# A change to a kernel

A Trainium2 kernel in raw Bass. Each change is traced through the code before it is run; then its result is given, and at the end why.

## The inputs

From the reference program:

~~~python
kernel_name = 'mk_dlrm_tower_d1_rec_r8_f7c4b3'
~~~

The reference program's inputs, by name, type and shape:

~~~text
r_dense_t: float32 [2048, 256]
ids: int32 [2048, 26]
tbl_0: float32 [12500, 64]
tbl_1: float32 [1250, 64]
tbl_2: float32 [125000, 64]
tbl_3: float32 [12500, 64]
tbl_4: float32 [1000, 64]
tbl_5: float32 [12500, 64]
tbl_6: float32 [1000, 64]
tbl_7: float32 [12500, 64]
tbl_8: float32 [125000, 64]
tbl_9: float32 [1000, 64]
tbl_10: float32 [1000, 64]
tbl_11: float32 [1000, 64]
tbl_12: float32 [1000, 64]
tbl_13: float32 [125000, 64]
tbl_14: float32 [12500, 64]
tbl_15: float32 [1250, 64]
tbl_16: float32 [1000, 64]
tbl_17: float32 [1250, 64]
tbl_18: float32 [1250, 64]
tbl_19: float32 [12500, 64]
tbl_20: float32 [12500, 64]
tbl_21: float32 [1000, 64]
tbl_22: float32 [12500, 64]
tbl_23: float32 [1000, 64]
tbl_24: float32 [1250, 64]
tbl_25: float32 [1250, 64]
W_top1: float32 [768, 512]
b_top1: float32 [512]
W_top2: float32 [512, 256]
b_top2: float32 [256]
W_top3: float32 [256, 1]
L0_rec_Wd: float32 [128, 256]
L0_rec_gd: float32 [128]
L0_rec_bd: float32 [128]
L0_rec_Ws: float32 [128, 64]
L0_rec_gs: float32 [128]
L0_rec_bs: float32 [128]
L0_rec_Wsi: float32 [32, 26]
L0_rec_gsi: float32 [32]
L0_rec_bsi: float32 [32]
L0_rec_Wl: float32 [512, 528]
L0_rec_gl: float32 [512]
L0_rec_bl: float32 [512]
~~~

## The kernel

This version passes the check below.

~~~python
from contextlib import ExitStack
import numpy as np
import concourse.bass as bass
from concourse import mybir
F32 = mybir.dt.float32
I32 = mybir.dt.int32
ALU = mybir.AluOpType
ACT = mybir.ActivationFunctionType
AX = mybir.AxisListType
P = 128
B = 2048
NS = 26
D = 64
E = 128
PR = 32
MAXD = 512
KEEP = 384
DD = 256
H1, H2 = 512, 256
EPS = 1e-5
UNIT = 128
NU = B // UNIT
BLK = 64
TILES = BLK * NS // P
COLS = 2 * D
SUP = 256
NSUP = B // SUP
GRP = 16
ZC = PR + 2
C0 = 2
CZ = C0 + ZC
SLOTS = 6
SPAN = ((0, 11, 2, 2), (11, 23, 4, 2), (23, 32, 6, 0))
BASE = (0, 22, 70)
QS = 8
KT1 = (KEEP + DD) // P
EB = 3
DB = 4
GROUPS = ((0, 4), (4, 7), (7, 10), (10, 13))
PIECES = ((0, 2), (2, 4), (4, 6))
HALVES = ((0, 2), (2, 4)), ((4, 6), (6, 7)), ((7, 9), (9, 10)), ((10, 12), (12, 13))
WIDE = 1
TILE = PR * WIDE
ROUNDS = ((0, 8),)
NR = len(ROUNDS)
def first_sample(t):
    return P * t // NS
def mix_pieces(h):
    out = []
    for t in range(GRP * NS * h // P, (GRP * NS * (h + 1) - 1) // P + 1):
        lo = max(GRP * h, first_sample(t))
        hi = min(GRP * (h + 1) - 1, (P * t + P - 1) // NS)
        out.append((t, lo, hi - lo + 1))
    return out
TURN_AT, GRAM_AT, SCALE_AT, MIX_AT, PROJ_AT, CHAIN_AT, PROD_AT, ZOUT_AT = 1, 1, 1, 2, 2, 2, 3, 3
XCOL_AT, SUMCOL_AT, MOVE_AT, FLAT_AT, TURNZ_AT, GAINZ_AT = 2, 3, 6, 8, 11, 12
TOP1_AT, TOP2_AT, TOP3_AT = (17, 18, 19), 23, 24
LAST = NSUP - 1
TAIL = 8 * LAST + 7
LAST1_AT, LAST2_AT, LAST3_AT = (TAIL + 5, TAIL + 9), (TAIL + 8, TAIL + 10), (TAIL + 9, TAIL + 11)
RELU1_AT, RELU2_AT = (TAIL + 6, TAIL + 10), (TAIL + 9, TAIL + 11)
STEPS = TAIL + 13
def chunk(s, lag):
    c = s - lag
    return (c // 4, c % 4) if 0 <= c < 4 * NU else None
def unit(s, lag):
    c = s - lag
    return c // 4 if c >= 0 and c % 4 == 0 and c // 4 < NU else None
def sup(s, lag):
    c = s - lag
    return c // 8 if c >= 0 and c % 8 == 0 and c // 8 < NSUP else None
def x_of(s, part):
    if s == part:
        return 0
    i = sup(s, part - 4)
    return i if i else None
def top1_of(s, part):
    if s == TAIL + (2, 2, 3)[part]:
        return LAST - 1
    j = sup(s, TOP1_AT[part])
    return j if j is not None and j < LAST - 1 else None
def top2_of(s):
    if s == TAIL + 4:
        return LAST - 1
    j = sup(s, TOP2_AT)
    return j if j is not None and j < LAST - 1 else None
def top3_of(s):
    if s == TAIL + 6:
        return LAST - 1
    j = sup(s, TOP3_AT)
    return j if j is not None and j < LAST - 1 else None
def col_of(s, lag):
    if s == lag:
        return 0
    u = unit(s, lag - 1)
    return u if u else None
def gains_z_of(s):
    if s == TAIL + 4:
        return NU - 2
    u = unit(s, GAINZ_AT)
    return u if u is not None and u != NU - 2 else None
def half_of(s, steps):
    return steps.index(s) if s in steps else None
def dlrm(nc, x_in, out):
    with ExitStack() as ctx:
        def sb(name, shape, dt=F32):
            return ctx.enter_context(nc.sbuf_tensor(name, shape, dt))
        def ps(name):
            return ctx.enter_context(nc.psum_tensor(name, [P, 512], F32))
        def sem(name):
            return ctx.enter_context(nc.semaphore(name))
        ids = sb("ids", [P, NU * 2 * TILES], I32)
        row0 = sb("row0", [P, 2 * TILES], I32)
        eye = sb("eye", [P, P])
        ones = sb("ones", [P, P])
        epsc = sb("epsc", [P, 1])
        wt2 = sb("wt2", [P, E])
        gsb = sb("gsb", [P, E])
        wc2 = sb("wc2", [P, P])
        gram_w = sb("gram_w", [P, P])
        proj = sb("proj", [P, E])
        mixrows = sb("mixrows", [P, TILES, PR])
        mixmask = sb("mixmask", [P, TILES, 6])
        mix_w = sb("mix_w", [P, TILES, 6, PR])
        cvec = sb("cvec", [P, PR])
        biasc = sb("biasc", [P, PR])
        small = sb("small", [P, 24])
        vecs = sb("vecs", [P, 21])
        gscol, gdcol, bdcol, gpcol, bpcol = (vecs[:, c:c + 1] for c in range(5))
        bscol, growcol = vecs[:, 5:6], vecs[:, 20:21]
        glc, blc = vecs[:, 6:9], vecs[:, 9:12]
        b1c, b2c, w3c = vecs[:, 12:16], vecs[:, 16:18], vecs[:, 18:20]
        gq = sb("gq", [P, SLOTS])
        bq = sb("bq", [P, QS])
        wdt = sb("wdt", [P, 2, E])
        wz = sb("wz", [P, SLOTS, MAXD])
        w1 = sb("w1", [P, KT1, H1])
        w2 = sb("w2", [P, 4, H2])
        sel = sb("sel", [P, 4, P])
        emb = sb("emb", [P, EB, TILES, COLS])
        embt = sb("embt", [P, 2, 512])
        prod = sb("prod", [P, TILES, COLS])
        wsib = prod[:, :, :].rearrange("p t c -> p (t c)")[:, 0:PR * NS].rearrange("p (v n) -> p v n", n=NS)
        var = sb("var", [P, 2 * TILES])
        std = sb("std", [P, 2 * TILES])
        us = sb("us", [P, 2, 512])
        tt = sb("tt", [P, 2, UNIT // WIDE, ZC, WIDE])
        sq = sb("sq", [P, 2 * GRP, PR])
        ssum = sb("ssum", [P, 2, 2 * GRP])
        sstd = sb("sstd", [P, 2, 2 * GRP])
        zbig = sb("zbig", [P, 2, WIDE, CZ, 32])
        wfull = sb("wfull", [P, QS, MAXD])
        zs = sb("zs", [P, 4, SLOTS, 32])
        zr = sb("zr", [P, SLOTS, P])
        zt = sb("zt", [P, 3, SUP])
        h1 = sb("h1", [P, 4, SUP])
        h2 = sb("h2", [P, 2, SUP])
        wx = h1[:, 0:2, :].rearrange("p c b -> p (c b)")
        zn = sb("zn", [P, KEEP])
        part = sb("part", [P, MAXD])
        hst = sb("hst", [P, 6])
        hmv = sb("hmv", [P, 2])
        hstd = sb("hstd", [P, 1])
        hrs = sb("hrs", [P, 1])
        dense = sb("dense", [P, DB, 2, SUP])
        xb = sb("xb", [P, 2, E])
        xs = sb("xs", [P, SUP])
        xsum = sb("xsum", [P, 2, 4, 32])
        xst = sb("xst", [P, 2, 6])
        xmv = sb("xmv", [P, 2, 2])
        xstd = sb("xstd", [P, 2])
        xrs = sb("xrs", [P, 2])
        yrow = sb("yrow", [1, SUP])
        bank_t, bank_g, bank_u = ps("bank_t"), ps("bank_g"), ps("bank_u")
        bank_y = [ps("bank_y0"), ps("bank_y1")]
        bank_z = ps("bank_z")
        bank_h, bank_m = ps("bank_h"), ps("bank_m")
        last_banks = (bank_t, bank_u, bank_y[0], bank_y[1])
        ld_ids, ld_small, ld_late, ld_mlp = sem("ld_ids"), sem("ld_small"), sem("ld_late"), sem("ld_mlp")
        ids_ok = sem("ids_ok")
        emb_in = [[sem(f"emb_in{e}_{c}") for c in range(4)] for e in range(EB)]
        dense_in = [sem(f"dense_in{c}") for c in range(DB)]
        pre_v, pre_p, pre_a = sem("pre_v"), sem("pre_p"), sem("pre_a")
        late_v, late_p, part_ok, ones_ok = sem("late_v"), sem("late_p"), sem("part_ok"), sem("ones_ok")
        turned, embt_ok, grammed, prod_ok = sem("turned"), sem("embt_ok"), sem("grammed"), sem("prod_ok")
        var_ok, vclip_ok, std_ok, rstd_ok, scaled = (
            sem("var_ok"), sem("vclip_ok"), sem("std_ok"), sem("rstd_ok"), sem("scaled"))
        mixed, u_ok, projected = sem("mixed"), sem("u_ok"), sem("projected")
        y_ok, sq_ok, ssum_ok, sstd_ok, srs_ok, t_ok = (
            sem("y_ok"), sem("sq_ok"), sem("ssum_ok"), sem("sstd_ok"), sem("srs_ok"), sem("t_ok"))
        xcol_ok, z_done, zc_ok, sumcol_ok = sem("xcol_ok"), sem("z_done"), sem("zc_ok"), sem("sumcol_ok")
        zs_in, zr_ok = [sem("zs_in0"), sem("zs_in1")], sem("zr_ok")
        flat_done, hst_ok, hmv_ok, hstd_ok, hrs_ok, zn_ok = (
            sem("flat_done"), sem("hst_ok"), sem("hmv_ok"), sem("hstd_ok"), sem("hrs_ok"), sem("zn_ok"))
        znt_done, zt_ok = sem("znt_done"), sem("zt_ok")
        top1_done, h1_ok = sem("top1_done"), sem("h1_ok")
        last_done = sem("last_done")
        top2_done, h2_ok, top3_done, y_out = sem("top2_done"), sem("h2_ok"), sem("top3_done"), sem("y_out")
        x_done, xst_ok, xmv_ok, xstd_ok, xrs_ok, xn_ok, xt_done, xs_ok, sx_done, sx_ok = (
            sem("x_done"), sem("xst_ok"), sem("xmv_ok"), sem("xstd_ok"), sem("xrs_ok"), sem("xn_ok"),
            sem("xt_done"), sem("xs_ok"), sem("sx_done"), sem("sx_ok"))
        stored = sem("stored")
        N_SMALL = 9
        N_LATE = 6
        def after(eng, s, value):
            if value > 0:
                eng.wait_ge(s, value)
        def rows_from(b, j, part):
            v0, v1, rows, col = SPAN[part]
            low = TILE * (j // WIDE) + j % WIDE + WIDE * v0
            return zbig[low:low + WIDE * (v1 - v0 - 1) + 1:WIDE, b, j % WIDE, col:col + SLOTS * rows, :]
        def rows_to(j, part):
            v0, v1, rows, col = SPAN[part]
            return zs[BASE[part]:BASE[part] + (v1 - v0) * rows, j]
        block = ctx.enter_context(nc.Block())
        @block.gpsimd
        def _(pool):
            pool.wait_ge(ids_ok, 1)
            for u in range(NU):
                e = u % EB
                for c in range(4):
                    after(pool, mixed, 4 * (u - EB) + min(c + 2, 4))
                    after(pool, turned, 4 * u + c - 2)
                    for part, (t0, t1) in enumerate(HALVES[c]):
                        if part == 1:
                            after(pool, z_done, NR * (4 * u + c - 5) + 1)
                        for t in range(t0, t1):
                            for a in range(2):
                                col = 2 * TILES * u + 2 * t + a
                                pool.indirect_dma_start(
                                    emb[:, e, t, D * a:D * a + D], None, x_in["tables"],
                                    bass.IndirectOffsetOnAxis(ap=ids[:, col:col + 1], axis=0),
                                ).then_inc(emb_in[e][c], 16)
        @block.sync
        def _(sp):
            def load_dense(i):
                after(sp, top1_done, 2 * (i - DB) + 2)
                sp.dma_start(dense[:, i % DB, :, :], x_in["dense"][:, :, SUP * i:SUP * i + SUP]
                             ).then_inc(dense_in[i % DB], 16)
            sp.dma_start(ids[:, :], x_in["ids"]).then_inc(ld_ids, 16)
            sp.dma_start(row0[:, :], x_in["row0"]).then_inc(ld_ids, 16)
            sp.dma_start(wt2[0:D, :], x_in["wst"]).then_inc(ld_small, 16)
            sp.dma_start(wt2[D:P, :], x_in["wst"]).then_inc(ld_small, 16)
            sp.dma_start(eye[:, :], x_in["eye"]).then_inc(ld_small, 16)
            sp.dma_start(gsb[:, :], x_in["gs"].partition_broadcast(P)).then_inc(ld_small, 16)
            sp.dma_start(vecs[:, :], x_in["vecs"]).then_inc(ld_small, 16)
            sp.dma_start(wdt[:, :, :], x_in["wdt"]).then_inc(ld_small, 16)
            sp.dma_start(mixrows[:, :, :], x_in["mixrows"]).then_inc(ld_small, 16)
            sp.dma_start(mixmask[:, :, :], x_in["mixmask"]).then_inc(ld_small, 16)
            sp.dma_start(wsib, x_in["wsi"].partition_broadcast(P)).then_inc(ld_small, 16)
            load_dense(0)
            sp.dma_start(wfull[:, :, :], x_in["wfull"]).then_inc(ld_late, 16)
            sp.dma_start(bq[:, :], x_in["bq"]).then_inc(ld_late, 16)
            sp.dma_start(wz[:, :, :], x_in["wrows"]).then_inc(ld_late, 16)
            sp.dma_start(gq[:, :], x_in["gq"]).then_inc(ld_late, 16)
            sp.dma_start(wx, x_in["wx"]).then_inc(ld_late, 16)
            sp.dma_start(sel[:, :, :], x_in["sel"]).then_inc(ld_late, 16)
            for i in range(1, DB):
                load_dense(i)
            sp.dma_start(w1[:, :, :], x_in["w1"]).then_inc(ld_mlp, 16)
            sp.dma_start(w2[:, :, :], x_in["w2"]).then_inc(ld_mlp, 16)
            def move_products(u):
                sp.wait_ge(zc_ok, 4 * NR * (u + 1))
                sp.wait_ge(sumcol_ok, u + 1)
                after(sp, zr_ok, u)
                for j in range(4 if u < NU - 1 else 2):
                    for part in range(3):
                        sp.dma_start(rows_to(j, part), rows_from(u % 2, j, part)).then_inc(zs_in[u % 2], 16)
            for s in range(STEPS):
                u = unit(s, MOVE_AT)
                if u is not None:
                    move_products(u)
                i = sup(s, TOP2_AT)
                if i is not None and i + DB < NSUP:
                    load_dense(i + DB)
            sp.wait_ge(stored, 16 * NSUP)
        @block.tensor
        def _(pe):
            pe.wait_ge(pre_v, 3)
            pe.transpose(bank_t[:, 0:P], wt2[:, :], eye[:, :]).then_inc(pre_p, 1)
            pe.wait_ge(pre_a, 1)
            pe.matmul(bank_u[:, 0:D], wc2[:, :], wc2[:, 0:D], start=True, stop=True).then_inc(pre_p, 1)
            pe.wait_ge(pre_a, 3)
            def turn(u, k):
                e, (t0, t1) = u % EB, GROUPS[k]
                pe.wait_ge(emb_in[e][k], 16 * 2 * (t1 - t0) * (u // EB + 1))
                after(pe, embt_ok, 4 * u + k)
                for t in range(t0, t1):
                    mm = pe.transpose(bank_t[:, P * (t - t0):P * (t - t0) + P], emb[:, e, t, :], eye[:, :])
                mm.then_inc(turned, 1)
            def gram(u, k):
                t0, t1 = GROUPS[k]
                pe.wait_ge(embt_ok, 4 * u + k + 1)
                after(pe, scaled, 4 * u + k)
                for t in range(t0, t1):
                    o = P * (t - t0)
                    mm = pe.matmul(bank_g[:, o:o + P], embt[:, k % 2, o:o + P], gram_w[:, :],
                                   start=True, stop=True)
                mm.then_inc(grammed, 1)
            def mix(u, h):
                e = u % EB
                pieces = mix_pieces(h)
                if u == 0 and h == 0:
                    pe.wait_ge(pre_v, 9)
                pe.wait_ge(scaled, 4 * u + h + 1)
                after(pe, u_ok, 4 * u + h)
                for c, (t, lo, cnt) in enumerate(pieces):
                    o = PR * (lo - GRP * h)
                    w0 = PR * (lo - first_sample(t))
                    mm = pe.matmul(
                        bank_u[:, o:o + PR * cnt], emb[:, e, t, :],
                        mix_w[:, t, :, :].rearrange("p s v -> p (s v)")[:, w0:w0 + PR * cnt],
                        start=(c == 0), stop=(c == len(pieces) - 1), skip_group_check=True)
                mm.then_inc(mixed, 1)
            def project(u, h):
                pe.wait_ge(u_ok, 4 * u + h + 1)
                after(pe, y_ok, 2 * (4 * u + h))
                for a in range(2):
                    q = slice(D * a, D * a + D)
                    mm = pe.matmul(bank_y[a][:, :], proj[q, :], us[q, h % 2, :], start=True, stop=True)
                mm.then_inc(projected, 1)
            def products(u, h, i):
                if i == 0:
                    pe.wait_ge(t_ok, 4 * u + h + 1)
                    pe.wait_ge(xcol_ok, u + 1)
                after(pe, zc_ok, NR * (4 * u + h) + i)
                g0, g1 = ROUNDS[i]
                for g in range(g0, g1):
                    for q in range(4 // WIDE):
                        o = ZC * WIDE * (g - g0)
                        some = tt[:, u % 2, 4 // WIDE * (8 * h + g) + q, :, :].rearrange("p c w -> p (c w)")
                        mm = pe.matmul(bank_z[TILE * q:TILE * q + TILE, o:o + ZC * WIDE],
                                       some[:, C0 * WIDE:ZC * WIDE], some, start=True, stop=True)
                mm.then_inc(z_done, 1)
            def flat(u, piece):
                s0, s1 = PIECES[piece]
                if piece == 0:
                    pe.wait_ge(zr_ok, u + 1)
                    after(pe, zt_ok, u)
                    if u == 0:
                        pe.wait_ge(late_v, 7)
                for s in range(s0, s1):
                    mm = pe.matmul(bank_h[:, :], zr[:, s, :], wz[:, s, :],
                                   start=(s == 0), stop=(s == SLOTS - 1))
                if s1 == SLOTS:
                    mm.then_inc(flat_done, 1)
            def turn_z(u):
                pe.wait_ge(zn_ok, u + 1)
                for c in range(3):
                    mm = pe.transpose(bank_h[:, P * c:P * c + P], zn[:, P * c:P * c + P], eye[:, :])
                mm.then_inc(znt_done, 1)
            def top1(j, piece):
                if piece == 0:
                    pe.wait_ge(zt_ok, 2 * j + 2)
                    pe.wait_ge(sx_ok, min(j + 3, NSUP))
                    after(pe, y_out, j)
                    if j == 0:
                        pe.wait_ge(ld_mlp, 32)
                if piece == 2:
                    pe.wait_ge(h1_ok, 2 * j + 1)
                for c in ((0,), (1,), (2, 3))[piece]:
                    for t in (3, 4, 0, 1, 2):
                        rhs = zt[:, t, :] if t < 3 else dense[:, j % DB, t - 3, :]
                        mm = pe.matmul(bank_m[:, SUP * (c % 2):SUP * (c % 2) + SUP],
                                       w1[:, t, P * c:P * c + P], rhs, start=(t == 3), stop=(t == 2))
                if piece > 0:
                    mm.then_inc(top1_done, 1)
            def open_last():
                pe.wait_ge(y_ok, 8 * NU)
                for c in range(4):
                    for t in (3, 4):
                        pe.matmul(last_banks[c][:, 0:UNIT], w1[:, t, P * c:P * c + P],
                                  dense[:, LAST % DB, t - 3, UNIT:2 * UNIT], start=(t == 3), stop=False)
            def last1(a):
                cols = slice(UNIT * a, UNIT * a + UNIT)
                pe.wait_ge(zt_ok, NU - 1 + a)
                if a == 0:
                    pe.wait_ge(scaled, 4 * NU)
                for c in range(4):
                    if a == 0:
                        o, first = bank_g[:, UNIT * c:UNIT * c + UNIT], (3, 4)
                    else:
                        o, first = last_banks[c][:, 0:UNIT], ()
                    for t in first + (0, 1, 2):
                        rhs = zt[:, t, cols] if t < 3 else dense[:, LAST % DB, t - 3, cols]
                        mm = pe.matmul(o, w1[:, t, P * c:P * c + P], rhs, start=(t == 3), stop=(t == 2))
                    if a == 1:
                        mm.then_inc(last_done, 1)
                if a == 0:
                    mm.then_inc(top1_done, 1)
            def last2(a):
                cols = slice(UNIT * a, UNIT * a + UNIT)
                pe.wait_ge(h1_ok, 2 * LAST + 1 + a)
                if a == 0:
                    pe.wait_ge(y_out, LAST)
                else:
                    pe.wait_ge(h2_ok, LAST + 1)
                for c in range(2):
                    for t in range(4):
                        mm = pe.matmul(bank_m[:, UNIT * c:UNIT * c + UNIT], w2[:, t, P * c:P * c + P],
                                       h1[:, t, cols], start=(t == 0), stop=(t == 3))
                mm.then_inc(top2_done, 1)
            def last3(a):
                cols = slice(UNIT * a, UNIT * a + UNIT)
                pe.wait_ge(h2_ok, LAST + 1 + a)
                pe.wait_ge(t_ok, 4 * NU)
                pe.wait_ge(zc_ok, 4 * NR * NU)
                for c in range(2):
                    mm = pe.matmul(bank_z[0:1, cols], w3c[:, c:c + 1], h2[:, c, cols],
                                   start=(c == 0), stop=(c == 1))
                mm.then_inc(top3_done, 1)
            def top2(j):
                pe.wait_ge(h1_ok, 2 * j + 2)
                pe.wait_ge(sx_ok, min(j + 4, NSUP))
                after(pe, y_out, j)
                for c in range(2):
                    for t in range(4):
                        mm = pe.matmul(bank_m[:, SUP * c:SUP * c + SUP], w2[:, t, P * c:P * c + P],
                                       h1[:, t, :], start=(t == 0), stop=(t == 3))
                mm.then_inc(top2_done, 1)
            def top3(j):
                pe.wait_ge(h2_ok, j + 1)
                for c in range(2):
                    mm = pe.matmul(bank_m[0:1, 0:SUP], w3c[:, c:c + 1], h2[:, c, :],
                                   start=(c == 0), stop=(c == 1))
                mm.then_inc(top3_done, 1)
            def dense_x(i):
                pe.wait_ge(dense_in[i % DB], 16 * (i // DB + 1))
                after(pe, sx_ok, i)
                after(pe, h1_ok, 2 * (i - 2))
                for a in range(2):
                    for c in range(2):
                        mm = pe.matmul(bank_m[:, E * a:E * a + E], dense[:, i % DB, c, P * a:P * a + P],
                                       wdt[:, c, :], start=(c == 0), stop=(c == 1))
                mm.then_inc(x_done, 1)
            def turn_x(i):
                pe.wait_ge(xn_ok, 2 * i + 2)
                for a in range(2):
                    mm = pe.transpose(bank_m[:, P * a:P * a + P], xb[:, a, :], eye[:, :])
                mm.then_inc(xt_done, 1)
            def sum_x(i):
                pe.wait_ge(xs_ok, i + 1)
                pe.matmul(bank_m[:, SUP:2 * SUP], ones[:, :], xs[:, :], start=True, stop=True
                          ).then_inc(sx_done, 1)
            def late(s):
                if s == 4:
                    pe.wait_ge(late_v, 2)
                    pe.matmul(bank_h[:, :], sel[:, 0, :], part[:, :], start=True, stop=True).then_inc(late_p, 1)
                if s == 5:
                    pe.wait_ge(late_v, 4)
                    pe.matmul(bank_h[:, :], sel[:, 1, :], part[:, :], start=True, stop=True).then_inc(late_p, 1)
                if s == 6:
                    pe.wait_ge(late_v, 5)
                    pe.matmul(bank_h[:, :], sel[:, 2, :], part[:, :], start=True, stop=True).then_inc(late_p, 1)
                if s == 7:
                    pe.wait_ge(late_v, 6)
                    pe.matmul(bank_h[:, :], sel[:, 3, :], wx, start=True, stop=True).then_inc(late_p, 1)
            for s in range(STEPS):
                c = chunk(s, TURN_AT)
                if c:
                    turn(*c)
                c = chunk(s, MIX_AT)
                if c:
                    mix(*c)
                c = chunk(s, GRAM_AT)
                if c:
                    gram(*c)
                c = chunk(s, PROJ_AT)
                if c:
                    project(*c)
                pd = chunk(s, PROD_AT)
                if pd:
                    products(*pd, 0)
                a = half_of(s, LAST1_AT)
                if a is not None:
                    last1(a)
                if s == TAIL + 5:
                    open_last()
                for piece in range(3):
                    j = top1_of(s, piece)
                    if j is not None:
                        top1(j, piece)
                    u = unit(s, FLAT_AT + piece)
                    if u is not None:
                        flat(u, piece)
                j = top3_of(s)
                if j is not None:
                    top3(j)
                j = top2_of(s)
                if j is not None:
                    top2(j)
                a = half_of(s, LAST2_AT)
                if a is not None:
                    last2(a)
                a = half_of(s, LAST3_AT)
                if a is not None:
                    last3(a)
                i = x_of(s, 0)
                if i is not None:
                    dense_x(i)
                i = x_of(s, 1)
                if i is not None:
                    turn_x(i)
                i = x_of(s, 2)
                if i is not None:
                    sum_x(i)
                u = unit(s, TURNZ_AT)
                if u is not None:
                    turn_z(u)
                late(s)
        @block.scalar
        def _(act):
            A = nc.scalar.activation
            act.wait_ge(pre_p, 1)
            act.copy(wc2[:, :], bank_t[:, 0:P]).then_inc(pre_a, 1)
            act.wait_ge(pre_p, 2)
            act.wait_ge(ones_ok, 1)
            act.mul(gram_w[0:D, 0:D], bank_u[0:D, 0:D], 1.0 / E).then_inc(pre_a, 1)
            act.mul(gram_w[D:P, D:P], bank_u[D:P, 0:D], 1.0 / E).then_inc(pre_a, 1)
            def rows_out(u, k):
                act.wait_ge(turned, 4 * u + k + 1)
                after(act, grammed, 4 * u + k - 1)
                w = P * (GROUPS[k][1] - GROUPS[k][0])
                act.copy(embt[:, k % 2, 0:w], bank_t[:, 0:w]).then_inc(embt_ok, 1)
            def root_e(u, k):
                act.wait_ge(vclip_ok, 4 * u + k + 1)
                c = slice(2 * GROUPS[k][0], 2 * GROUPS[k][1])
                A(std[:, c], var[:, c], ACT.Sqrt).then_inc(std_ok, 1)
            def mixed_out(u, h):
                act.wait_ge(mixed, 4 * u + h + 1)
                after(act, projected, 4 * u + h - 1)
                act.copy(us[:, h % 2, :], bank_u[:, :]).then_inc(u_ok, 1)
            def squares(u, h, a):
                act.wait_ge(y_ok, 2 * (4 * u + h) + a + 1)
                if a == 0:
                    after(act, ssum_ok, 4 * u + h)
                n = GRP // WIDE
                q0 = n * (2 * h + a)
                A(sq[:, GRP * a:GRP * a + GRP, :].rearrange("p (q w) v -> p q v w", w=WIDE),
                  tt[:, u % 2, q0:q0 + n, C0:ZC, :], ACT.Square).then_inc(sq_ok, 1)
            def root_s(u, h):
                act.wait_ge(ssum_ok, 4 * u + h + 1)
                A(sstd[:, h % 2, :], ssum[:, h % 2, :], ACT.Sqrt, bias=epsc[:, 0:1], scale=1.0 / PR
                  ).then_inc(sstd_ok, 1)
            def products_out(u, h, i):
                act.wait_ge(z_done, NR * (4 * u + h) + i + 1)
                if h == 0 and i == 0:
                    after(act, zs_in[u % 2], 12 * 16 * (u // 2))
                g0, g1 = ROUNDS[i]
                act.copy(zbig[:, u % 2, :, C0:CZ, 8 * h + g0:8 * h + g1],
                         bank_z[:, 0:ZC * WIDE * (g1 - g0)].rearrange("p (g c w) -> p w c g", c=ZC, w=WIDE)
                         ).then_inc(zc_ok, 1)
            def z_rows(u):
                act.wait_ge(zs_in[u % 2], 12 * 16 * (u // 2 + 1))
                after(act, flat_done, u)
                act.copy(zr[:, :, :].rearrange("p s (j g) -> p s j g", j=4),
                         zs[:, :, :, :].rearrange("p j s g -> p s j g")).then_inc(zr_ok, 1)
            def xcol(u):
                act.wait_ge(xs_ok, u // 2 + 1)
                after(act, z_done, 4 * NR * (u - 1))
                act.copy(tt[:, u % 2, :, 0, :],
                         xs[:, UNIT * (u % 2):UNIT * (u % 2) + UNIT].rearrange("p (q w) -> p q w", w=WIDE)
                         ).then_inc(xcol_ok, 1)
            def place_sum_x(u):
                act.wait_ge(sx_ok, u // 2 + 1)
                after(act, zs_in[u % 2], 12 * 16 * (u // 2))
                for q in range(4 // WIDE):
                    rows = slice(TILE * q, TILE * q + TILE)
                    ins = act.copy(zbig[rows, u % 2, :, 0, :], xsum[rows, u % 2, WIDE * q:WIDE * q + WIDE, :])
                ins.then_inc(sumcol_ok, 1)
            def root_x(i):
                act.wait_ge(xmv_ok, i + 1)
                A(xstd[:, :], xmv[:, :, 1], ACT.Sqrt, bias=epsc[:, 0:1]).then_inc(xstd_ok, 1)
            def gains_x(i):
                act.wait_ge(xt_done, i + 1)
                after(act, sx_done, i)
                after(act, xcol_ok, 2 * i)
                A(xs[:, :].rearrange("p (a g j) -> p a j g", a=2, j=4),
                  bank_m[:, 0:SUP].rearrange("p (a j g) -> p a j g", a=2, j=4),
                  ACT.Identity, scale=gdcol, bias=bdcol).then_inc(xs_ok, 1)
            def sum_x_out(i):
                act.wait_ge(sx_done, i + 1)
                after(act, sumcol_ok, 2 * i)
                act.copy(xsum[:, :, :, :], bank_m[:, SUP:2 * SUP].rearrange("p (a g j) -> p a j g", a=2, j=4)
                         ).then_inc(sx_ok, 1)
            def root_h(u):
                act.wait_ge(hmv_ok, u + 1)
                A(hstd[:, :], hmv[:, 1:2], ACT.Sqrt, bias=epsc[:, 0:1]).then_inc(hstd_ok, 1)
            def gains_z(u):
                act.wait_ge(znt_done, u + 1)
                if u % 2 == 0:
                    after(act, top1_done, u)
                for c in range(3):
                    ins = A(zt[:, c, P * (u % 2):P * (u % 2) + P], bank_h[:, P * c:P * c + P], ACT.Identity,
                            scale=glc[:, c:c + 1], bias=blc[:, c:c + 1])
                ins.then_inc(zt_ok, 1)
            def relu1(j, pair):
                act.wait_ge(top1_done, 2 * j + pair + 1)
                if pair == 0:
                    after(act, top2_done, j)
                for c in (2 * pair, 2 * pair + 1):
                    ins = A(h1[:, c, :], bank_m[:, SUP * (c % 2):SUP * (c % 2) + SUP],
                            ACT.Relu, bias=b1c[:, c:c + 1])
                ins.then_inc(h1_ok, 1)
            def last_relu1(a):
                cols = slice(UNIT * a, UNIT * a + UNIT)
                if a == 0:
                    act.wait_ge(top1_done, 2 * LAST + 1)
                    act.wait_ge(top2_done, LAST)
                for c in range(4):
                    if a == 1:
                        act.wait_ge(last_done, c + 1)
                    o = last_banks[c][:, 0:UNIT] if a else bank_g[:, UNIT * c:UNIT * c + UNIT]
                    ins = A(h1[:, c, cols], o, ACT.Relu, bias=b1c[:, c:c + 1])
                ins.then_inc(h1_ok, 1)
            def last_relu2(a):
                cols = slice(UNIT * a, UNIT * a + UNIT)
                act.wait_ge(top2_done, LAST + 1 + a)
                act.wait_ge(top3_done, LAST)
                for c in range(2):
                    ins = A(h2[:, c, cols], bank_m[:, UNIT * c:UNIT * c + UNIT], ACT.Relu, bias=b2c[:, c:c + 1])
                ins.then_inc(h2_ok, 1)
            def last_store():
                act.wait_ge(top3_done, LAST + 2)
                act.wait_ge(stored, 16 * LAST)
                act.copy(yrow[:, :], bank_z[0:1, 0:SUP]).then_inc(y_out, 1)
                act.wait_ge(y_out, LAST + 1)
                act.dma_start(out[:, SUP * LAST:SUP * LAST + SUP], yrow[:, :]).then_inc(stored, 16)
            def move_rest():
                act.wait_ge(zc_ok, 4 * NR * NU)
                act.wait_ge(sumcol_ok, NU)
                act.wait_ge(zr_ok, NU - 1)
                for j in range(2, 4):
                    for part in range(3):
                        act.dma_start(rows_to(j, part), rows_from((NU - 1) % 2, j, part)
                                      ).then_inc(zs_in[(NU - 1) % 2], 16)
            def relu2(j):
                act.wait_ge(top2_done, j + 1)
                after(act, top3_done, j)
                for c in range(2):
                    ins = A(h2[:, c, :], bank_m[:, SUP * c:SUP * c + SUP], ACT.Relu,
                            bias=b2c[:, c:c + 1])
                ins.then_inc(h2_ok, 1)
            def store_y(j):
                act.wait_ge(top3_done, j + 1)
                after(act, stored, 16 * j)
                act.copy(yrow[:, :], bank_m[0:1, 0:SUP]).then_inc(y_out, 1)
                act.wait_ge(y_out, j + 1)
                act.dma_start(out[:, SUP * j:SUP * j + SUP], yrow[:, :]).then_inc(stored, 16)
            for s in range(STEPS):
                c = chunk(s, GRAM_AT)
                if c:
                    rows_out(*c)
                c = chunk(s, PROJ_AT)
                if c:
                    mixed_out(*c)
                u = gains_z_of(s)
                if u is not None and u != NU - 2:
                    gains_z(u)
                j = top1_of(s, 2)
                if j is not None:
                    relu1(j, 0)
                j = top1_of(s - 1, 2)
                if j is not None:
                    relu1(j, 1)
                j = top2_of(s - 1)
                if j is not None:
                    relu2(j)
                j = top3_of(s - 1)
                if j is not None:
                    store_y(j)
                a = half_of(s, RELU1_AT)
                if a is not None:
                    last_relu1(a)
                a = half_of(s, RELU2_AT)
                if a is not None:
                    last_relu2(a)
                if s == TAIL + 12:
                    last_store()
                i = x_of(s - 1, 1)
                if i is not None:
                    gains_x(i)
                i = x_of(s - 1, 2)
                if i is not None:
                    sum_x_out(i)
                u = unit(s, TURNZ_AT)
                if u is not None:
                    root_h(u)
                i = x_of(s, 1)
                if i is not None:
                    root_x(i)
                pj, se, pd = chunk(s, CHAIN_AT), chunk(s, SCALE_AT), chunk(s, ZOUT_AT)
                if se:
                    root_e(*se)
                if pj:
                    squares(*pj, 0)
                    squares(*pj, 1)
                if pd:
                    products_out(*pd, 0)
                if pd == (NU - 1, 3):
                    move_rest()
                if pj:
                    root_s(*pj)
                u = col_of(s, XCOL_AT)
                if u is not None:
                    xcol(u)
                u = col_of(s, SUMCOL_AT)
                if u is not None:
                    place_sum_x(u)
                if gains_z_of(s) == NU - 2:
                    gains_z(NU - 2)
                u = unit(s - 1, MOVE_AT)
                if u is not None:
                    z_rows(u)
        @block.vector
        def _(dve):
            TT = dve.tensor_tensor
            dve.memset(epsc[:, :], EPS)
            dve.memset(ones[:, :], 1.0)
            dve.memset(gram_w[:, :], 0.0)
            dve.memset(zs[:, :, :, :], 0.0)
            dve.memset(zbig[:, :, :, 1, :], 1.0)
            dve.memset(tt[:, :, :, 1, :], 1.0).then_inc(ones_ok, 1)
            dve.wait_ge(ld_ids, 32)
            drawn = ids[:, :].rearrange("p (u c) -> p u c", c=2 * TILES)
            TT(drawn, drawn,
               row0[:, :].unsqueeze(1).broadcast_to([P, NU, 2 * TILES]), ALU.add).then_inc(ids_ok, 1)
            dve.wait_ge(ld_small, 16 * N_SMALL)
            dve.wait_ge(ones_ok, 1)
            dve.tensor_reduce(small[:, 0:1], wt2[:, :], AX.X, ALU.add).then_inc(pre_v, 1)
            dve.wait_ge(pre_v, 1)
            dve.tensor_scalar(small[:, 1:2], small[:, 0:1], 1.0 / E, None, ALU.mult).then_inc(pre_v, 1)
            dve.wait_ge(pre_v, 2)
            dve.tensor_scalar(wt2[:, :], wt2[:, :], small[:, 1:2], None, ALU.subtract).then_inc(pre_v, 1)
            dve.wait_ge(pre_v, 3)
            TT(proj[:, :], wt2[:, :], gsb[:, :], ALU.mult)
            dve.tensor_reduce(small[:, 2:2 + TILES], mixrows[:, :, :], AX.X, ALU.add).then_inc(pre_v, 1)
            dve.tensor_reduce(cvec[:, :], wsib, AX.X, ALU.add).then_inc(pre_v, 1)
            dve.wait_ge(pre_v, 5)
            dve.scalar_tensor_tensor(out=mixrows[:, :, :],
                                     in0=small[:, 2:2 + TILES].unsqueeze(2).broadcast_to([P, TILES, PR]),
                                     scalar=-1.0 / PR, in1=mixrows[:, :, :], op0=ALU.mult, op1=ALU.add
                                     ).then_inc(pre_v, 1)
            dve.tensor_reduce(small[:, 16:17], cvec[:, :], AX.X, ALU.add).then_inc(pre_v, 1)
            dve.wait_ge(pre_v, 7)
            dve.scalar_tensor_tensor(out=biasc[:, :], in0=small[:, 16:17].broadcast_to([P, PR]),
                                     scalar=-1.0 / PR, in1=cvec[:, :], op0=ALU.mult, op1=ALU.add
                                     ).then_inc(pre_v, 1)
            for s in range(6):
                ins = TT(mix_w[:, :, s, :], mixrows[:, :, :],
                         mixmask[:, :, s:s + 1].broadcast_to([P, TILES, PR]), ALU.mult)
            ins.then_inc(pre_v, 1)
            dve.wait_ge(pre_v, 9)
            dve.tensor_scalar(biasc[:, :], biasc[:, :], bscol, None, ALU.mult).then_inc(pre_v, 1)
            def late(s):
                if s == 3:
                    dve.wait_ge(ld_late, 16 * N_LATE)
                    dve.tensor_scalar(part[:, :], wfull[:, 0, :], bq[:, 0:1], None, ALU.mult).then_inc(part_ok, 1)
                    for q in range(1, QS):
                        dve.wait_ge(part_ok, q)
                        dve.scalar_tensor_tensor(out=part[:, :], in0=wfull[:, q, :], scalar=bq[:, q:q + 1],
                                                 in1=part[:, :], op0=ALU.mult, op1=ALU.add).then_inc(part_ok, 1)
                    dve.wait_ge(part_ok, QS)
                    dve.tensor_scalar(small[:, 18:19], bpcol, E / 2.0, None, ALU.mult).then_inc(late_v, 1)
                    dve.tensor_scalar(sel[:, 0:2, :], sel[:, 0:2, :], gpcol, None, ALU.mult)
                    dve.tensor_scalar(sel[:, 3, :], sel[:, 3, :], bpcol, None, ALU.mult)
                    dve.tensor_scalar(gq[:, :], gq[:, :], growcol, None, ALU.mult).then_inc(late_v, 1)
                if s == 4:
                    dve.wait_ge(late_v, 2)
                    dve.tensor_scalar(sel[:, 2, :], sel[:, 2, :], small[:, 18:19], None, ALU.mult)
                    for q in range(SLOTS):
                        ins = dve.tensor_scalar(wz[:, q, :], wz[:, q, :], gq[:, q:q + 1], None, ALU.mult)
                    ins.then_inc(late_v, 1)
                if s in (5, 6, 7, 8):
                    q = (3, 1, 1, 0)[s - 5]
                    dve.wait_ge(late_v, s - 2)
                    dve.wait_ge(late_p, s - 4)
                    TT(wz[:, q, :], wz[:, q, :], bank_h[:, :], ALU.add).then_inc(late_v, 1)
            def times_e(u, k):
                t0, t1 = GROUPS[k]
                dve.wait_ge(grammed, 4 * u + k + 1)
                TT(prod[:, t0:t1, :].rearrange("p t c -> p (t c)"), bank_g[:, 0:COLS * (t1 - t0)],
                   emb[:, u % EB, t0:t1, :].rearrange("p t c -> p (t c)"), ALU.mult).then_inc(prod_ok, 1)
            def reduce_e(u, k):
                t0, t1 = GROUPS[k]
                c = slice(2 * t0, 2 * t1)
                dve.wait_ge(prod_ok, 4 * u + k + 1)
                dve.tensor_reduce(var[:, c], prod[:, t0:t1, :].rearrange("p t (a d) -> p (t a) d", a=2), AX.X,
                                  ALU.add).then_inc(var_ok, 1)
                dve.wait_ge(var_ok, 4 * u + k + 1)
                dve.tensor_scalar(var[:, c], var[:, c], 0.0, EPS, ALU.max, ALU.add).then_inc(vclip_ok, 1)
            def scale_e(u, k):
                t0, t1 = GROUPS[k]
                dve.wait_ge(std_ok, 4 * u + k + 1)
                rstd = bank_g[:, 0:2 * (t1 - t0)]
                dve.reciprocal(rstd, std[:, 2 * t0:2 * t1]).then_inc(rstd_ok, 1)
                dve.wait_ge(rstd_ok, 4 * u + k + 1)
                rows = emb[:, u % EB, t0:t1, :].rearrange("p t (a d) -> p (t a) d", a=2)
                TT(rows, rows, rstd.unsqueeze(2).broadcast_to([P, 2 * (t1 - t0), D]), ALU.mult
                   ).then_inc(scaled, 1)
            def add_bias(u, h):
                dve.wait_ge(projected, 4 * u + h + 1)
                if h == 0:
                    after(dve, z_done, 4 * NR * (u - 1))
                if u == 0 and h == 0:
                    dve.wait_ge(pre_v, 10)
                n = GRP // WIDE
                for a in range(2):
                    q0 = n * (2 * h + a)
                    TT(tt[:, u % 2, q0:q0 + n, C0:ZC, :],
                       bank_y[a][:, :].rearrange("p (q w v) -> p q v w", w=WIDE, v=PR),
                       biasc[:, :].unsqueeze(1).unsqueeze(3).broadcast_to([P, n, PR, WIDE]), ALU.add
                       ).then_inc(y_ok, 1)
            def sum_s(u, h):
                dve.wait_ge(sq_ok, 2 * (4 * u + h) + 2)
                dve.tensor_reduce(ssum[:, h % 2, :], sq[:, :, :], AX.X, ALU.add).then_inc(ssum_ok, 1)
            def scale_t(u, h):
                dve.wait_ge(sstd_ok, 4 * u + h + 1)
                after(dve, zc_ok, NR * (4 * u + h))
                srs = bank_z[:, 512 - 2 * GRP:512]
                dve.reciprocal(srs, sstd[:, h % 2, :]).then_inc(srs_ok, 1)
                dve.wait_ge(srs_ok, 4 * u + h + 1)
                n = 2 * GRP // WIDE
                y = tt[:, u % 2, n * h:n * h + n, C0:ZC, :]
                TT(y, y, srs.rearrange("p (q w) -> p q w", w=WIDE).unsqueeze(2).broadcast_to([P, n, PR, WIDE]),
                   ALU.mult).then_inc(t_ok, 1)
            def stats_x(i):
                dve.wait_ge(x_done, i + 1)
                for a in range(2):
                    ins = dve.bn_stats(xst[:, a, :], bank_m[:, E * a:E * a + E])
                ins.then_inc(xst_ok, 1)
                dve.wait_ge(xst_ok, i + 1)
                for a in range(2):
                    ins = dve.bn_aggr(xmv[:, a, :], xst[:, a, :])
                ins.then_inc(xmv_ok, 1)
            def norm_x(i):
                dve.wait_ge(xstd_ok, i + 1)
                dve.reciprocal(xrs[:, :], xstd[:, :]).then_inc(xrs_ok, 1)
                dve.wait_ge(xrs_ok, i + 1)
                after(dve, xt_done, i)
                for a in range(2):
                    dve.tensor_scalar(xb[:, a, :], bank_m[:, E * a:E * a + E], xmv[:, a, 0:1], xrs[:, a:a + 1],
                                      ALU.subtract, ALU.mult).then_inc(xn_ok, 1)
            def stats_h(u):
                dve.wait_ge(flat_done, u + 1)
                dve.bn_stats(hst[:, :], bank_h[:, :]).then_inc(hst_ok, 1)
                dve.wait_ge(hst_ok, u + 1)
                dve.bn_aggr(hmv[:, :], hst[:, :]).then_inc(hmv_ok, 1)
            def norm_h(u):
                dve.wait_ge(hstd_ok, u + 1)
                dve.reciprocal(hrs[:, :], hstd[:, :]).then_inc(hrs_ok, 1)
                dve.wait_ge(hrs_ok, u + 1)
                after(dve, znt_done, u)
                dve.tensor_scalar(zn[:, :], bank_h[:, 0:KEEP], hmv[:, 0:1], hrs[:, :],
                                  ALU.subtract, ALU.mult).then_inc(zn_ok, 1)
            for s in range(STEPS):
                u = unit(s, TURNZ_AT)
                if u is not None:
                    stats_h(u)
                i = x_of(s, 1)
                if i is not None:
                    stats_x(i)
                pj, se = chunk(s, CHAIN_AT), chunk(s, SCALE_AT)
                if se:
                    times_e(*se)
                    reduce_e(*se)
                if u is not None:
                    norm_h(u)
                if i is not None:
                    norm_x(i)
                if pj:
                    add_bias(*pj)
                if se:
                    scale_e(*se)
                if pj:
                    sum_s(*pj)
                    scale_t(*pj)
                late(s)
def order():
    g, j = np.divmod(np.arange(UNIT), 4)
    return (UNIT * np.arange(NU)[:, None] + 32 * j + g).reshape(-1)
def kernel(**inputs):
    import concourse.bacc as bacc
    from concourse.bass_utils import run_bass_kernel_spmd
    g = {k: np.asarray(v) for k, v in inputs.items()}
    tables = [g[f"tbl_{f}"] for f in range(NS)]
    at = order()
    by_unit = g["ids"][at].reshape(NU, 4, 2, GRP, NS).transpose(0, 2, 1, 3, 4)
    row = np.arange(BLK * NS).reshape(TILES, P).T
    starts = np.concatenate([[0], np.cumsum([t.shape[0] for t in tables])[:-1]]).astype(np.int32)
    first = np.array([first_sample(t) for t in range(TILES)])
    p, q = np.meshgrid(np.arange(PR), np.arange(PR), indexing="ij")
    hi, lo = np.maximum(p, q) + 1, np.minimum(p, q) + 1
    wl = np.concatenate([g["L0_rec_Wl"], np.zeros((MAXD, 1), np.float32)], axis=1).T
    pair = np.where(p == q, wl.shape[0] - 1, hi * (hi - 1) // 2 + lo)
    wfull = wl[pair].reshape(PR, 4, QS, MAXD).transpose(1, 0, 2, 3).reshape(P, QS, MAXD)
    vec = np.concatenate([np.repeat(np.arange(v0, v1), rows) for v0, v1, rows, _ in SPAN])
    run = np.concatenate([np.tile(np.arange(rows), v1 - v0) for v0, v1, rows, _ in SPAN])
    col0 = np.concatenate([np.full((v1 - v0) * rows, c) for v0, v1, rows, c in SPAN])
    spare = P - len(vec)
    vec, run, col0 = (np.concatenate([a, np.full(spare, x)])[:, None] for a, x in ((vec, 0), (run, 0), (col0, 99)))
    col = col0 + SLOTS * run + np.arange(SLOTS)[None, :]
    other = np.clip(col - 4, 0, PR - 1)
    mixed = (col >= 4) & (col - 4 < vec)
    none = wl.shape[0] - 1
    of_x = np.arange(PR) * (np.arange(PR) + 1) // 2
    wrows = wl[np.where(mixed, pair[vec, other], np.where(col == 2, of_x[vec], none))]
    gq = np.where(mixed, g["L0_rec_gsi"][other], np.float32(1.0))
    wx = np.zeros((P, MAXD), np.float32)
    wx[0:PR] = wl[of_x]
    sel = np.zeros((P, 4, P), np.float32)
    for v in range(PR):
        part = [v0 <= v < v1 for v0, v1, _, _ in SPAN].index(True)
        sel[v::PR, 0 if part == 2 else 1, BASE[part] + (v - SPAN[part][0]) * SPAN[part][2]] = 1.0
        sel[v::PR, 2, BASE[2]] = 1.0
        sel[v, 3, BASE[2]] = 1.0
    dense_t = g["r_dense_t"].T
    w1 = g["W_top1"]
    w1 = np.concatenate([w1[0:KEEP], w1[MAXD:MAXD + DD]], axis=0)
    def tiles_of(w):
        return w.reshape(w.shape[0] // P, P, w.shape[1]).transpose(1, 0, 2)
    def cols(v, n):
        return v.reshape(n, P).T
    def four(v):
        return np.tile(v, 4)[:, None]
    def by_quadrant(v):
        return np.repeat(v.reshape(4, QS), PR, axis=0)
    vecs = [g["L0_rec_gs"][:, None], g["L0_rec_gd"][:, None], g["L0_rec_bd"][:, None],
            four(g["L0_rec_gsi"]), four(g["L0_rec_bsi"]), g["L0_rec_bs"][:, None],
            cols(g["L0_rec_gl"][0:KEEP], 3), cols(g["L0_rec_bl"][0:KEEP], 3),
            cols(g["b_top1"], 4), cols(g["b_top2"], 2), cols(g["W_top3"][:, 0], 2),
            g["L0_rec_gsi"][vec[:, 0]][:, None]]
    arrays = {
        "tables": np.concatenate(tables, axis=0),
        "ids": by_unit.reshape(NU, 2, TILES, P).transpose(3, 0, 2, 1).reshape(P, NU * 2 * TILES),
        "row0": np.repeat(starts[row % NS], 2, axis=1),
        "eye": np.eye(P, dtype=np.float32),
        "wst": g["L0_rec_Ws"].T,
        "gs": g["L0_rec_gs"],
        "vecs": np.concatenate(vecs, axis=1),
        "wdt": tiles_of(g["L0_rec_Wd"].T),
        "mixrows": g["L0_rec_Wsi"].T[row % NS],
        "mixmask": (row // NS - first[None, :])[:, :, None] == np.arange(6),
        "wsi": g["L0_rec_Wsi"],
        "wfull": wfull,
        "wrows": wrows,
        "wx": wx,
        "gq": gq,
        "bq": by_quadrant(g["L0_rec_bsi"]),
        "sel": sel,
        "w1": tiles_of(w1),
        "w2": tiles_of(g["W_top2"]),
        "dense": tiles_of(dense_t),
    }
    arrays["mixmask"] = arrays["mixmask"].astype(np.float32)
    nc = bacc.Bacc("TRN2", target_bir_lowering=False, num_devices=1)
    aps, feed = {}, {}
    for name, a in arrays.items():
        a = np.ascontiguousarray(a)
        feed[f"in_{name}"] = a
        aps[name] = nc.dram_tensor(f"in_{name}", a.shape, mybir.dt.from_np(a.dtype), kind="ExternalInput").ap()
    out = nc.dram_tensor("out_y", (1, B), F32, kind="ExternalOutput").ap()
    dlrm(nc, aps, out)
    res = run_bass_kernel_spmd(nc, [feed], core_ids=[0])
    return res.results[0]["out_y"].reshape(B, 1)
~~~

## The check

Each version is built for the chip and then run in the instruction-level simulator with its race detector on. The run must end, and the outputs must be finite and agree with the reference within bounds. A version can fail by a data race, a semaphore race, a deadlock, NaN or inf, wrong values, a read of memory that it has not written, or a refusal by the build. The simulator fills memory that was never written with NaN and refuses most reads of bytes that still belong to an earlier tile. The race detector takes semaphore waits and drains, with what follows from them, as order. Queue order serves between TensorE's matmuls and transposes, except in the row-tile case below; on another engine it does not order a compute instruction's write after an earlier compute instruction's read, whatever the distance. It also counts as data races, when nothing orders them, two engines on one PSUM bank and 32-partition quadrant, reads included; two matmuls from different row tiles of one tiling mode into one bank and quadrant; and two Pool instructions in which different Q7 cores both read or both write the same 16 partitions, the cores being counted from each operand's start partition. A wait on an engine's compute instruction covers its earlier compute instructions. Most reads of SBUF or PSUM bytes last written under another tensor's name are refused, padding included.

## Change 1, to the kernel above

~~~diff
--- before.py
+++ after.py
@@ -39,9 +39,9 @@
 GROUPS = ((0, 4), (4, 7), (7, 10), (10, 13))
 PIECES = ((0, 2), (2, 4), (4, 6))
 HALVES = ((0, 2), (2, 4)), ((4, 6), (6, 7)), ((7, 9), (9, 10)), ((10, 12), (12, 13))
-WIDE = 1
+WIDE = 2
 TILE = PR * WIDE
-ROUNDS = ((0, 8),)
+ROUNDS = ((0, 4), (4, 8))
 NR = len(ROUNDS)
 def first_sample(t):
     return P * t // NS
@@ -483,6 +483,8 @@
                     u = unit(s, FLAT_AT + piece)
                     if u is not None:
                         flat(u, piece)
+                if pd:
+                    products(*pd, 1)
                 j = top3_of(s)
                 if j is not None:
                     top3(j)
@@ -697,6 +699,8 @@
                     squares(*pj, 1)
                 if pd:
                     products_out(*pd, 0)
+                if pd:
+                    products_out(*pd, 1)
                 if pd == (NU - 1, 3):
                     move_rest()
                 if pj:
@@ -854,6 +858,7 @@
                 dve.tensor_scalar(zn[:, :], bank_h[:, 0:KEEP], hmv[:, 0:1], hrs[:, :],
                                   ALU.subtract, ALU.mult).then_inc(zn_ok, 1)
             for s in range(STEPS):
+                late(s)
                 u = unit(s, TURNZ_AT)
                 if u is not None:
                     stats_h(u)
@@ -875,7 +880,6 @@
                 if pj:
                     sum_s(*pj)
                     scale_t(*pj)
-                late(s)
 def order():
     g, j = np.divmod(np.arange(UNIT), 4)
     return (UNIT * np.arange(NU)[:, None] + 32 * j + g).reshape(-1)
~~~

### Trace

1. Hunks in order.
   - `WIDE` 1→2 and `ROUNDS` to two rounds: TILE=64, NR=2. This touches the shapes of `tt` and `zbig`, the `bank_z` columns, the DMA rows, and every count with NR.
   - PE: `products(*pd, 1)` after top1/flat. It touches `bank_z`, `z_done`, `zc_ok`.
   - ACT: `products_out(*pd, 1)`. It touches `bank_z`, `zbig`, `zc_ok`.
   - DVE: `late(s)` moves from the end of a step to its start. It touches `part`, `sel`, `wz`, `bank_h`, `late_v`.

2. Space. `zbig` grows from 2·1·36·32·4 = 9216 to 18432 bytes; `tt` stays 2·64·34·2·4 = 34816. All the tensors total about 188,120 bytes per partition, against about 208 KiB usable as the Trainium skill's SBUF page puts it. It fits.

3. Indices of `products`. `2*(8h+g)+q` ends at 2·31+1 = 63 of 64. The stationary slice 4:68 is 64 columns, the moving one 68. Outputs are partitions 0–63 and 64–127, columns 68·(g−g0), up to 272. The scratch `bank_z[:, 480:512]` is clear. All contractions start at row 0, so no two row tiles arise. Each matmul is its own group with `start=True`, so cleared bits harm no accumulation.

4. Layout. Row 64q+2v+w, column 2c+w' holds products of samples 4g+2q+w and 4g+2q+w'. Does the cross part w≠w' leak? `products_out` stores [w', c, g]; `rows_from` takes `low = 64*(j//2) + j%2 + 2*v0`, step 2, and plane `j % WIDE`, so w=w'. For j=3, part 2: low=64+1+46=111, last row 127. In bounds. The DMA steps partitions in dim 0 only; the rule of one row per step is stated for compute engines.

5. Values elsewhere. `bank_y` viewed (8,2,32) gives sample 2q+w; `biasc` broadcasts to [P,8,32,2]. `squares` writes `sq` in sample order, and `srs` viewed (16,2) scales the same samples. `xcol` uses the same split. `place_sum_x` copies 64 rows at 0 and 64; plane w of quarter pair q receives `xsum` index 2q+w. The memsets of column 1 cover both planes. Operands have at most three free dimensions.

6. `bank_z` conflicts. For chunk c, round 0 waits `t_ok` c+1 and `zc_ok` 2c; round 1 waits `zc_ok` 2c+1, the copy of round 0. Chunk 0: 0 then 1; chunk 30: 60 then 61; chunk 63: 126 then 127. The ACT copies wait `z_done` 2c+1 and 2c+2. DVE's `scale_t` waits `zc_ok` 2c, so both earlier copies are done. No pair of engines is left unordered.

7. Buffer reuse. `add_bias` and `xcol` wait `z_done` 8(u−1): all eight rounds of unit u−2. SP waits `zc_ok` 8(u+1). `products_out` waits for the `zs_in` total 192·(u//2) before the first write of a unit; there are still 12 DMAs per unit. `move_rest` comes after both copies and waits 128. Pool's `NR*(4u+c-5)+1` reaches only round 0 of that chunk, but slot reuse of `emb` rests on `mixed`, not on it.

8. Does round 1 after flat/top1 form a cycle? Step 8: PE's `flat(0,0)` waits `late_v` 7, then issues `products(1,1,1)`. DVE's `scale_t` of chunk 6 waits `zc_ok` 12, which needs that round. With `late(8)` at the step's end this would be a cycle; moved to the front, `late(8)` waits `late_v` 6 and `late_p` 4, from PE step 7's end. It closes.

9. Other waits before round 1. `flat(u,0)` at 8+4u waits `zt_ok` u; `gains_z(u-1)` is issued in ACT's same step, ahead of `products_out`, and needs `turn_z` of PE step 7+4u. `zr_ok` comes from ACT step 7+4u. `top1(j,2)` waits `h1_ok` 2j+1, from `relu1(j,0)`, also ahead of `products_out`. `y_out` j at step 17+8j comes from `store_y`, likewise ahead. At step 66, `relu1(6,0)` precedes the copies of chunk 63. The final steps wait 128 on `zc_ok`, which has been reached.

10. Early `late`. Step 3 waits 96 on `ld_late`, whose loads SP issues without earlier blocking waits. Steps 5–8 wait `late_p` 1–4, issued at the ends of PE steps 4–7. PE step 4 needs DVE work only through step 3 (`scaled` 3, `t_ok` 2), and similarly later, so DVE step 5 may wait for it. Each PE write of `bank_h` waits the `late_v` of the preceding read: 4, 5, 6, then 7 for flat. The view `wx` on `h1` is read by PE at step 7, and `relu1` follows far later through `top1` after flat.

11. Weighing. No fault is found. The riskiest new access is round 1 overwriting `bank_z[:, 0:272]` while ACT copies round 0; `after(pe, zc_ok, NR * (4 * u + h) + i)` closes it. The riskiest wait is step 8's, closed by `late(s)` at the front. The forecast is a pass.

Verdict before the run: it passes the check (chance of passing: 88 in 100).

### Result

The version passed the check. It also gave the right result on a Trainium2 chip.

## Why change 1 passed

A near version deadlocked:

~~~text
DeadlockException: Deadlock detected!
simulate(): machine quiescent with 42 timeline(s) still parked — deadlock:
  core 0 I-1514: parked on SemWait { wait: SyncWait { sync_type: semaphore, id: 148, ant_name: Some("zc_ok"), wait_mode: sem_ge_imm, wait_value: Some(16), wait_reg: None }, receive_overhead_ns: 0 }
  core 0 I-2039: parked on SemWait { wait: SyncWait { sync_type: semaphore, id: 124, ant_name: Some("late_v"), wait_mode: sem_ge_imm, wait_value: Some(7), wait_reg: None }, receive_overhead_ns: 29 }
[cut]
~~~

From that version to this one:

~~~diff
--- before.py
+++ after.py
@@ -859,4 +859,5 @@
                                   ALU.subtract, ALU.mult).then_inc(zn_ok, 1)
             for s in range(STEPS):
+                late(s)
                 u = unit(s, TURNZ_AT)
                 if u is not None:
@@ -880,5 +881,4 @@
                     sum_s(*pj)
                     scale_t(*pj)
-                late(s)
 def order():
     g, j = np.divmod(np.arange(UNIT), 4)
~~~

The tightest place is PE step 8. `flat(0, 0)` waits `pe.wait_ge(late_v, 7)`, and only after it does PE issue `products(1, 1, 1)`, chunk 5. On DVE, `scale_t` of chunk 6 runs in step 8 and waits `after(dve, zc_ok, NR * (4 * u + h))`, which is 12, so it needs the copy of that very round. The seventh `late_v` increment comes from `late(8)`. With `late(s)` at the front of the DVE step, it needs only `late_v` 6 and `late_p` 4, both from step 7, so PE is released.

In the near version `late(s)` follows `scale_t(*pj)`. `zc_ok` stops at 11. ACT waits in `products_out(1, 1, 1)` for `z_done` 12, ahead of `root_s` of chunk 6, so DVE stops in `scale_t` at `sstd_ok` 7, before it even reaches its wait for `zc_ok` 12. `late_v` stays at 6 and PE waits for 7: a cycle. I-2039, parked on `late_v` 7, is likely PE's `flat(0, 0)`. I-1514, on `zc_ok` 16, is likely SP's `move_products(1)`, 4·2·2, a bystander; DVE's wait is likely in the cut part.

With `WIDE = 1`, `late(s)` also stood last. There the only round of chunk 5 preceded `flat`, and `scale_t` needed just `zc_ok` 6. The rule is from the code: each engine meets its waits in program order.

The trace in hindsight. The forecast was right, and step 8 decided it: it named the cycle that the near version met and the moved line that breaks it. The DVE wait that it names, `zc_ok` 12, comes after `sstd_ok` 7 in `scale_t`; DVE stops at the latter, which needs the same round through ACT's program order.

Step 10 is false in "PE step 4 needs DVE work only through step 3". Round 1 of chunk 1 waits `zc_ok` 3; ACT reaches that copy after `squares` of chunk 2, which waits `y_ok` 6 from DVE step 4. The conclusion stands, because `late(5)` comes after DVE step 4.

Step 9 is false for u=15 in "issued in ACT's same step": `gains_z(14)` is at step 67, `flat(15, 0)` at 68. Neither step has products.

The pass settles the doubts over layout and `bank_z` reuse for the check.

To carry over. When one PE batch is split and its second half is placed behind another blocking wait, trace which engine supplies that wait and whether, in its own program order, it first waits for the second half. Count the startup steps as well as the steady loop.
